# A change to a kernel

A Trainium2 kernel in raw Bass for eight cores. Each change is traced through the code before it is run; then its result is given, and at the end why.

## The inputs

From the reference program:

~~~python
kernel_name = 'mk_seq_postln_d1_jaxref_r4_db0c2b'
~~~

The reference program's inputs, by name, type and shape, before any split over the cores:

~~~text
L0_attn_hidden_states: float32 [2, 2048, 512]
L0_attn_Wq: float32 [512, 512]
L0_attn_bq: float32 [512]
L0_attn_Wk: float32 [256, 512]
L0_attn_bk: float32 [256]
L0_attn_Wv: float32 [256, 512]
L0_attn_bv: float32 [256]
L0_attn_Wo: float32 [512, 512]
L0_attn_bo: float32 [512]
L0_attn_rand_matrix: float32 [16, 32]
L0_ffn_gate_W_packed: int32 [4096, 256]
L0_ffn_gate_scales: float32 [4096, 16]
L0_ffn_up_W_packed: int32 [4096, 256]
L0_ffn_up_scales: float32 [4096, 16]
L0_ffn_down_W_packed: int32 [512, 2048]
L0_ffn_down_scales: float32 [512, 128]
~~~

## The kernel

This version passes the check below. Parts that the changes do not touch are left out, as marked.

~~~python
from contextlib import ExitStack
import concourse.bass as bass
from concourse import mybir
ALU = mybir.AluOpType
ACT = mybir.ActivationFunctionType
AX = mybir.AxisListType
F32 = mybir.dt.float32
# ... lines 8 to 13 stand in the diff
HEADS = 16
KV_HEADS = 8
GROUP = HEADS // KV_HEADS
D = HID // HEADS
E = D // 2
BATCH = 2
SEQ = 2048
TOKENS = BATCH * SEQ
MLP = 4096
TB = TOKENS // CORES
QUARTERS = SEQ // TB
TT = TB // P
KT = HID // P
KVW = KV_HEADS * D
QKV = HID + 2 * KVW
HALF_HEADS = HEADS // 2
HALF_ROWS = TB // 2
QK_JOBS = (KVW + HID) // P
JOBS_OF = (range(0, 4), range(4, 6))
NORM_HEADS = KV_HEADS + HEADS
FIRST_HEADS = KV_HEADS + HALF_HEADS
UNITS = 2 * TT
CH = 512
CHUNKS = MLP // CH
NT = CH // P
UC = 512
UNIT_KINDS = (("hidden", 0), ("hidden", 1), ("hidden", 2), ("down", 0), ("hidden", 3), ("down", 1))
UPC = len(UNIT_KINDS)
ALL_UNITS = CHUNKS * UPC
UW = 2 * UC
WBUF = UPC * 2 * UW
# ... lines 45 to 47 left out
FFN_SCALE = 256.0
INTER_SCALE = 0.25
G_SCALE = X1_SCALE * FFN_SCALE
FP4_BITS = 2.0 ** 14
LN_EPS = 1e-5
NORM_EPS = 1e-6
TWO_PI = 6.283185307179586
HALF_TURN = 3.1415925
ROUND = 1.5 * 2.0 ** 23
GELU_C = 0.7978845608028654
# ... lines 58 to 63 stand in the diff
C_BIAS = C_SIGN + 1
C_END = C_BIAS + QK_JOBS
BOTH = ((0, HALF_ROWS), (HALF_ROWS, TB))
STEPS = ([(0, lo, hi) for lo, hi in BOTH] + [(c, 0, TB) for c in range(1, CHUNKS - 1)] +
         [(CHUNKS - 1, lo, hi) for lo, hi in BOTH])
TURNS = [(c, nt, lo, hi) for c, lo, hi in STEPS for nt in range(NT)]
LAST = len(TURNS)
# ... lines 71 to 73 left out
    return max(t for t, (c, _, lo, hi) in enumerate(TURNS) if c == chunk and (row is None or lo <= row < hi))
def unit_of(chunk, kind, n):
    return chunk * UPC + UNIT_KINDS.index((kind, n))
def units_of_turn(turn):
    return UNIT_PLAN.get(turn, ())
class Own:
    def __init__(self, eng, sem):
        self.eng, self.sem, self.n = eng, sem, 0
    def tick(self, ins):
        ins.then_inc(self.sem, 1)
        self.n += 1
    def wait(self, but=0):
        self.eng.wait_ge(self.sem, self.n - but)
    def done(self, ins):
        self.tick(ins)
        self.wait()
def build(nc, xblk, x_rows, wqkv_d, wo_d, r_d, consts_d, bv_d, bo_d, table_d, codes_d, scales_d, out):
    with ExitStack() as ctx:
        def sb(name, cols, dt=F32):
            return ctx.enter_context(nc.sbuf_tensor(name, [P, cols], dt))
        def sem(name):
            return ctx.enter_context(nc.semaphore(name))
        def carve(t, off, cols, dt=F32):
            size = 2 if t.dtype == F16 else 4
            nbytes = cols * (2 if dt in (F16, U16) else 4)
            v = t[:, off // size:(off + nbytes) // size]
            return v if t.dtype == dt else v.bitcast(dt)
        WCOLS = QKV // 2
        PART = KT * WCOLS
        ZA = sb("zone_a", HALF_HEADS * KV_HEADS * TT * D)
        ZB = sb("zone_b", QK_JOBS * 3 * TB)
        ZC = sb("zone_c", 2 * 2 * PART, F16)
        ZD = sb("zone_d", 4 * HALF_HEADS * KV_HEADS * E)
        W0 = sb("weights_0", WBUF, F16)
        XT = sb("x_transposed", 2 * KT * TB, F16)
# ... lines 109 to 122 stand in the diff
                     ("turns", 2 * FIRST_HEADS * E))
        MISC = sb("misc", sum(n for _, n in misc_cols))
        part_of, at = {}, 0
        for name, n in misc_cols:
            part_of[name] = MISC[:, at:at + n]
            at += n
        cst, bv, bo, stat = (part_of[n] for n in ("cst", "bv", "bo", "stat"))
        biases, scratch, turns = (part_of[n] for n in ("biases", "scratch", "turns"))
        rdir = part_of["rdir"]
        norms = part_of["norms"].rearrange("p (t n) -> p t n", t=TT)
        score = part_of["score"].rearrange("p (u n) -> p u n", u=UNITS)
# ... lines 134 to 141 stand in the diff
        weights = [W0[:, :], carve(ZA, 0, WBUF, F16), carve(ZB, 0, WBUF, F16)]
        wqkv = ZC[:, :].rearrange("p (c h k n) -> p c h k n", c=2, h=2, k=KT)
        zbuf = carve(ZC, 0, 2 * TB).rearrange("p (b n) -> p b n", b=2)
        gelu = carve(ZC, 8 * TB, 2 * TB).rearrange("p (b n) -> p b n", b=2)
        inter32 = carve(ZC, 16 * TB, 2 * TB).rearrange("p (b n) -> p b n", b=2)
        dif = ZD[:, :].rearrange("p (u n) -> p u n", u=4)
        inter = carve(ZD, 0, NT * 2 * TB, F16).rearrange("p (s h n) -> p s h n", s=NT, h=2)
        xt = XT[:, :].rearrange("p (h k n) -> p h k n", h=2, k=KT)
# ... lines 150 to 158 stand in the diff
            return slice(0, FIRST_HEADS) if half == 0 else slice(FIRST_HEADS, NORM_HEADS)
        def unit_weights(u, half):
            base = ((u % UPC) * 2 + half) * UW
            return weights[(u // UPC) % 3][:, base:base + UW]
        def hidden_weight(c, m, kt, half, nt):
            base = (kt % 2) * UC + (kt // 2 * 2 + m) * P
            return unit_weights(unit_of(c, "hidden", nt), half)[:, base:base + P]
        def down_weight(c, nt, half):
            return unit_weights(unit_of(c, "down", nt // 2), half)[:, (nt % 2) * UC:(nt % 2 + 1) * UC]
        def two(t, n, cols):
            return t[:, (n % 2) * cols:(n % 2 + 1) * cols]
# ... lines 170 to 179 stand in the diff
        biases_loaded = sem("out_biases_loaded")
        wo_loaded, rows_loaded, rows_biased = sem("wo_loaded"), sem("rows_loaded"), sem("rows_biased")
        codes_loaded = [sem(f"codes_loaded_{b}") for b in range(2)]
        scales_loaded = [sem(f"scales_loaded_{b}") for b in range(2)]
        zeroed = sem("zeroed")
        x_hi, x_lo = sem("x_hi"), sem("x_lo")
        wqkv_hi, wqkv_lo = sem("wqkv_hi"), sem("wqkv_lo")
        prepared = sem("prepared")
        job_ready, rotated = sem("job_ready"), sem("rotated")
        value_ready, value_used = sem("value_ready"), sem("value_used")
# ... lines 190 to 197 stand in the diff
        sum_ready = sem("sum_ready")
# ... lines 199 to 205 stand in the diff
        inter_ready, inter_hi, inter_lo = sem("inter_ready"), sem("inter_hi"), sem("inter_lo")
        down_ready = sem("down_ready")
        out_ready, out_written = sem("out_ready"), sem("out_written")
        own_sem, own_dq_sem = sem("vector_own"), sem("vector_own_dequant")
        block = ctx.enter_context(nc.Block())
# ... lines 211 to 244 stand in the diff
        @block.sync
        def _(sp):
            def load_weights(c, k):
                sp.dma_start(wraw[:, c, k, :], wqkv_d[c, k]).then_inc(wraw_loaded[c][k], 16)
            for k in range(KT):
                sp.dma_start(xs[:, k, :], xblk[:, k * TB:(k + 1) * TB]).then_inc(x_loaded[k], 16)
                load_weights(0, k)
# ... lines 252 to 271 stand in the diff
                sp.dma_start(out[rt * P:(rt + 1) * P, :], rows[:, rt, :]).then_inc(out_written, 16)
            sp.wait_ge(out_written, 16 * TT)
        @block.gpsimd
        def _(pool):
            def x_low(k):
                pool.wait_ge(x_hi, k + 1)
                nc.gpsimd.tensor_tensor(xt[:, 1, k, :], xs[:, k, :], xt[:, 0, k, :], ALU.subtract).then_inc(x_lo, 1)
            def rows_bias(rt):
                if rt == 0:
# ... lines 281 to 309 stand in the diff
                act.wait_ge(wraw_loaded[c][k], 16)
                nc.scalar.activation(wqkv[:, c, 0, k, :], wraw[:, c, k, :], ACT.Copy, scale=W_SCALE).then_inc(wqkv_hi, 1)
            def square(k):
                act.wait_ge(job_ready, k + 1)
                nc.scalar.activation(squares[:, k, :], job[k], ACT.Square, bias=biases[:, k:k + 1]).then_inc(squared, 1)
            def root(half):
                act.wait_ge(norm_summed, half + 1)
                heads = head_slice(half)
                nc.scalar.activation(norms[:, :, heads],
# ... lines 319 to 335 stand in the diff
                nc.scalar.activation(ot[:, rt % 2, :], row_bank[rt], ACT.Copy).then_inc(ot_ready, 1)
            def keep_high(rt):
                act.wait_ge(tr_ready, rt + 1)
                nc.scalar.activation(xt[:, 0, :, rt * P:(rt + 1) * P], row_bank[rt].rearrange("p (k n) -> p k n", k=KT),
                                     ACT.Copy, scale=X1_SCALE).then_inc(x1_hi, 1)
# ... lines 341 to 349 stand in the diff
                if u % UPC == 0:
                    if chunk == 1:
                        act.wait_ge(sum_ready, TT // 2)
                    elif chunk == 2:
                        act.wait_ge(sum_ready, TT)
                    elif chunk >= 3:
                        act.wait_ge(down_ready, downs_before(last_turn(chunk - 3) + 1))
                nc.scalar.activation(unit_weights(u, 0), two(W32, u, UW), ACT.Copy).then_inc(weight_hi, 1)
            def gate_square(t):
                _, _, lo, hi = TURNS[t]
                act.wait_ge(gate_ready, t + 1)
                ge(act, inter_ready, t - 1)
                nc.scalar.activation(zbuf[:, t % 2, lo:hi], gate[t % 2][:, lo:hi], ACT.Square,
                                     scale=GELU_A ** 0.5 / G_SCALE).then_inc(gate_squared, 1)
            def tanh(t):
                _, _, lo, hi = TURNS[t]
                act.wait_ge(z_ready, t + 1)
                nc.scalar.activation(zbuf[:, t % 2, lo:hi], zbuf[:, t % 2, lo:hi], ACT.Tanh,
                                     scale=GELU_C / G_SCALE).then_inc(tanh_ready, 1)
            def inter_high(t):
                _, nt, lo, hi = TURNS[t]
                act.wait_ge(inter_ready, t + 1)
                ge(act, down_ready, downs_before(t - NT + 1))
                nc.scalar.activation(inter[:, nt, 0, lo:hi], inter32[:, t % 2, lo:hi], ACT.Copy).then_inc(inter_hi, 1)
            for k in range(KT):
                act.wait_ge(x_loaded[k], 16)
                nc.scalar.activation(xt[:, 0, k, :], xs[:, k, :], ACT.Copy).then_inc(x_hi, 1)
                weights_high(0, k)
            steps = {"square": square, "root": root, "sine": sine, "rescore": rescore, "turned": turned,
                     "keep_high": keep_high, "narrow": narrow, "whi": weight_high,
                     "weights_high": lambda k: weights_high(1, k), "prepared": lambda _: act.wait_ge(prepared, 2)}
            for step, n in SCALAR_ORDER:
                steps[step](n)
# ... lines 383 to 397 stand in the diff
            own_dq = Own(dve, own_dq_sem)
            def weights_low(c, k):
                dve.wait_ge(wqkv_hi, c * KT + k + 1)
                nc.vector.scalar_tensor_tensor(wqkv[:, c, 1, k, :], wraw[:, c, k, :], W_SCALE, wqkv[:, c, 0, k, :],
                                               ALU.mult, ALU.subtract).then_inc(wqkv_lo, 1)
            def prepare(_):
                dve.wait_ge(constants_loaded, 16 * 2)
                nc.vector.tensor_scalar(biases, cst[:, C_BIAS:C_END], W_SCALE, None, ALU.mult).then_inc(prepared, 1)
                nc.vector.tensor_scalar(rdir[:, 4 * E:], rdir[:, 4 * E:], cst[:, C_SIGN:C_SIGN + 1], None,
                                        ALU.mult).then_inc(prepared, 1)
                dve.wait_ge(prepared, 2)
            def rotate(k):
# ... lines 410 to 416 left out
            def value(pair):
# ... lines 418 to 420 left out
                nc.vector.scalar_tensor_tensor(
                    val[:, 2 * pair:2 * pair + 2, :], value_bank[pair].rearrange("p (t n) -> p t n", t=2), 1.0 / W_SCALE,
                    bv.unsqueeze(1).to_broadcast([P, 2, KVW]), ALU.mult, ALU.add).then_inc(value_used, 1)
            def norm_inverse(half):
                dve.wait_ge(norm_ready, half + 1)
                r = norms[:, :, head_slice(half)]
                own.done(nc.vector.tensor_scalar(r, r, NORM_EPS * W_SCALE, TWO_PI, ALU.max, ALU.mult))
                nc.vector.reciprocal(r, r).then_inc(norm_used, 1)
            def normalise(n):
                half, tiles = (0, slice(2 * n, 2 * n + 2)) if n < 2 else (1, slice(0, TT))
                bank_ = feat[half][n % 2]
# ... lines 432 to 450 stand in the diff
                of_pair = lambda base: stat[:, base + pair.start:base + pair.stop]
                y, t, v4 = of_pair(36), of_pair(40), of_pair(32)
                own.done(nc.vector.tensor_scalar(v4, var, LN_EPS, 4.0, ALU.add, ALU.mult))
                own.tick(nc.vector.tensor_scalar(t.bitcast(I32), v4.bitcast(I32), 1, None, ALU.logical_shift_right))
                own.tick(nc.vector.tensor_scalar(of_pair(44), var, LN_EPS, 16.0, ALU.add, ALU.mult))
                own.wait(but=1)
                own.tick(nc.vector.tensor_scalar(y.bitcast(I32), t.bitcast(I32), -1.0, RSQRT_SEED, ALU.mult, ALU.add))
                own.tick(nc.vector.tensor_scalar(of_pair(48), var, LN_EPS, 64.0, ALU.add, ALU.mult))
                own.wait()
                for v in (48, 44, 32):
                    for rt in pair:
                        y, t = stat[:, 36 + rt:37 + rt], stat[:, 40 + rt:41 + rt]
                        if v != 48:
                            own.wait(but=1)
                        own.tick(nc.vector.tensor_scalar(t, y, y, stat[:, v + rt:v + rt + 1], ALU.mult, ALU.mult))
                    for rt in pair:
                        y, t = stat[:, 36 + rt:37 + rt], stat[:, 40 + rt:41 + rt]
                        own.wait(but=1)
                        own.tick(nc.vector.scalar_tensor_tensor(y, t, -3.0, y, ALU.add, ALU.mult))
            def moments(rt, psum, scale):
                own.done(nc.vector.scalar_tensor_tensor(rows[:, rt, :], psum, scale, rows[:, rt, :], ALU.mult, ALU.add))
                own.done(nc.vector.bn_stats(stat[:, 6 * rt:6 * rt + 6], rows[:, rt, :]))
                nc.vector.memset(scratch, 0.0)
                own.done(nc.vector.bn_aggr(stat[:, 24 + 2 * rt:26 + 2 * rt], stat[:, 6 * rt:6 * rt + 6]))
            def standardise(rt):
                return nc.vector.tensor_scalar(rows[:, rt, :], rows[:, rt, :], stat[:, 24 + 2 * rt:25 + 2 * rt],
                                               stat[:, 36 + rt:37 + rt], ALU.subtract, ALU.mult)
# ... lines 478 to 484 stand in the diff
                    own.wait(but=1 - rt % 2)
                    standardise(rt).then_inc(x1_ready, 1)
            def second_moments(half):
                pair = (2 * half, 2 * half + 1)
                for rt in pair:
                    t = last_turn(CHUNKS - 1, rt * P)
                    dve.wait_ge(down_ready, downs_before(t) + rt - TURNS[t][2] // P + 1)
                    own.tick(nc.vector.scalar_tensor_tensor(rows[:, rt, :], down[rt], 1.0 / (INTER_SCALE * FFN_SCALE),
                                                            rows[:, rt, :], ALU.mult, ALU.add))
                for rt in pair:
                    own.wait(but=1)
                    own.tick(nc.vector.bn_stats(stat[:, 6 * rt:6 * rt + 6], rows[:, rt, :]))
                for rt in pair:
                    own.wait(but=1)
                    own.tick(nc.vector.bn_aggr(stat[:, 24 + 2 * rt:26 + 2 * rt], stat[:, 6 * rt:6 * rt + 6]))
                own.wait()
            def second_norm(half):
                inverse_root(half)
                for rt in (2 * half, 2 * half + 1):
                    own.wait(but=1 - rt % 2)
                    standardise(rt).then_inc(out_ready, 1)
            def keep_low(rt):
                dve.wait_ge(x1_hi, rt + 1)
                nc.vector.scalar_tensor_tensor(
# ... lines 509 to 543 stand in the diff
                for step, n in VECTOR_EARLY.get(t, ()):
                    steps[step](n)
                _, _, lo, hi = TURNS[t]
                b = t % 2
                units = units_of_turn(t)
                dve.wait_ge(gate_squared, t + 1)
                nc.vector.scalar_tensor_tensor(zbuf[:, b, lo:hi], zbuf[:, b, lo:hi], 1.0, gate[b][:, lo:hi],
# ... lines 551 to 556 stand in the diff
                dve.wait_ge(up_ready, t + 1)
                ge(dve, inter_lo, t - 1)
                nc.vector.scalar_tensor_tensor(inter32[:, b, lo:hi], up[b][:, lo:hi], 0.5 * INTER_SCALE / G_SCALE ** 2,
# ... lines 560 to 567 stand in the diff
        def _(pe):
            def warm_up(_):
# ... lines 570 to 579 stand in the diff
                for kt in range(KT):
                    pe.wait_ge(x_lo, kt + 1)
                    pe.wait_ge(wqkv_lo, part * KT + kt + 1)
                    for k in JOBS_OF[part]:
# ... lines 584 to 589 left out
            def project_values(pair):
                if pair == 0:
                    pe.wait_ge(wqkv_lo, 2 * KT)
# ... lines 593 to 600 left out
            def sum_squares(half):
                for s in JOBS_OF[half]:
                    pe.wait_ge(squared, s + 1)
                    for tt in range(TT):
                        at = tt * NORM_HEADS + 4 * s
# ... lines 606 to 608 left out
            def directions(n):
                half, tt = divmod(n, TT)
                if tt == 0:
                    pe.wait_ge(prepared, 2)
# ... lines 613 to 615 left out
                for s in JOBS_OF[half]:
                    at = (tt % per_bank) * width + (s - JOBS_OF[half].start) * 4 * E
# ... lines 618 to 621 left out
                last.then_inc(feat_ready, 1)
            def sum_heads(rt):
                half, quarter = divmod(rt, 2)
                if rt == 0:
# ... lines 626 to 631 stand in the diff
                    for g in range(KV_HEADS):
                        last = nc.tensor.matmul(
                            row_bank[rt].rearrange("p (k h j) -> p k h j", k=KT, h=KT)[:, :, h, :],
                            prod[half][:, quarter * KT + h, g, :, :].rearrange("p t d -> p (t d)"), ident,
# ... lines 636 to 645 left out
            def turn_x1(rt):
                pe.wait_ge(x1_ready, rt + 1)
                for kt in range(KT):
                    lo = (kt // 2) * 2 * P + kt % 2
                    last = nc.tensor.transpose(row_bank[rt][:, kt * P:(kt + 1) * P], rows[:, rt, lo:lo + 2 * P - 1:2], ident)
                last.then_inc(tr_ready, 1)
            def hidden(ps, m, t):
                c, nt, lo, hi = TURNS[t]
# ... lines 654 to 658 left out
            def down_product(t):
                c, nt, lo, hi = TURNS[t]
                pe.wait_ge(weight_lo, unit_of(c, "down", nt // 2) + 1)
                pe.wait_ge(inter_lo, t + 1)
                for rt in range(lo // P, hi // P):
                    for a, h in HALVES:
                        last = nc.tensor.matmul(down[rt], inter[:, nt, a, rt * P:(rt + 1) * P], down_weight(c, nt, h),
# ... lines 666 to 672 stand in the diff
            for t in range(LAST):
                for step, n in TENSOR_EARLY.get(t, ()):
                    steps[step](n)
                c, nt, lo, hi = TURNS[t]
# ... lines 677 to 682 stand in the diff
                for step, n in TENSOR_BETWEEN.get(t, ()):
                    steps[step](n)
                if t >= 2:
# ... lines 686 to 719 stand in the diff
TENSOR_EARLY = {1: [("project_o", 3)]}
TENSOR_BETWEEN = {3: [("turn_x1", 2), ("turn_x1", 3)]}
FIRST_UNITS = 6
UNIT_PLAN = {}
# ... lines 724 to 727 left out
ROW_SHAPE = (BATCH, TT, HEADS // TT, QUARTERS, SEQ // HEADS // QUARTERS, HID)
# ... lines 729 to 753 left out
    rt = a["attn_rand_matrix"].T
# ... lines 755 to 758 left out
    x_rows = x.reshape(ROW_SHAPE).transpose(0, 3, 1, 2, 4, 5).reshape(CORES, TT, P, HID)
# ... lines 760 to 795 left out
~~~

## The check

Each version is built for the chip and then run in the instruction-level simulator with its race detector on. The run must end, and the outputs must be finite and agree with the reference within bounds. A version can fail by a data race, a semaphore race, a deadlock, NaN or inf, wrong values, a read of memory that it has not written, or a refusal by the build. The simulator fills memory that was never written with NaN and refuses most reads of bytes that still belong to an earlier tile.

## Change 1, to the kernel above

~~~diff
--- before.py
+++ after.py
@@ -8,6 +8,8 @@
 F16 = mybir.dt.float16
 I32 = mybir.dt.int32
 U16 = mybir.dt.uint16
+U8 = mybir.dt.uint8
+F8 = mybir.dt.float8e5
 P = 128
 CORES = 8
 HID = 512
@@ -58,6 +60,9 @@
 GELU_A = 0.044715
 RSQRT_SEED = float(0x5F3759DF - (2 << 23) - (1 << 31))
 WARM_UPS = 10
+PAIRS = HALF_HEADS * KV_HEADS
+SCORE_SCALE = -2.0 * GROUP / D
+SCORE_SHIFT = GROUP * E / D / SCORE_SCALE
 C_IDENT = 0
 C_ONES4 = C_IDENT + P
 C_SIGN = C_ONES4 + 4
@@ -109,14 +114,14 @@
         WO = sb("wo_rows", KT * HID)
         XROWS = sb("rows", TT * HID)
         TAB = sb("rotary_table", 2 * TB)
-        ANG = sb("angles", TT * NORM_HEADS * E)
+        ANG = sb("angles", 512 + TT * KV_HEADS * E)
         V = sb("values", TT * KVW)
         OT = sb("o_transposed", 2 * KT * P)
         CODES = sb("code_ring", 2 * UC, I32)
         SCL = sb("scale_ring", 2 * UC)
-        C16 = sb("codes16", 2 * UC, U16)
-        BITS = sb("fp4_bits", 2 * UW, U16)
-        SIGN = sb("fp4_sign", UW, U16)
+        C8 = sb("codes8", 2 * UC, U8)
+        BITS = sb("fp4_bits", 2 * UW, U8)
+        SIGN = sb("fp4_sign", UW, U8)
         W32 = sb("weights32", 2 * UW)
         misc_cols = (("cst", C_END), ("rdir", 2 * 4 * E), ("bv", KVW), ("bo", HID), ("norms", TT * NORM_HEADS),
                      ("score", UNITS * HALF_HEADS * KV_HEADS), ("stat", 56), ("biases", QK_JOBS), ("scratch", 1),
@@ -134,8 +139,7 @@
         ident = cst[:, C_IDENT:C_IDENT + P]
         wraw = carve(ZA, 0, 2 * PART).rearrange("p (c k n) -> p c k n", c=2, k=KT)
         xs = carve(ZA, 8 * PART, KT * TB).rearrange("p (k n) -> p k n", k=KT)
-        ring32 = ([carve(ZA, at, 2 * TB) for at in (0, 8 * TB, 8 * PART, 8 * PART + 8 * TB)] +
-                  [carve(ZC, at, 2 * TB) for at in (0, 8 * TB)])
+        ring32 = [carve(ZB, 8 * TB * k, 2 * TB) for k in range(QK_JOBS)]
         squares = carve(ZB, QK_JOBS * 8 * TB, QK_JOBS * TB).rearrange("p (s n) -> p s n", s=QK_JOBS)
         prod = [carve(z, 0, HALF_HEADS * KV_HEADS * TT * D).rearrange("p (h g t d) -> p h g t d", h=HALF_HEADS,
                                                                     g=KV_HEADS, t=TT) for z in (ZA, ZB)]
@@ -150,9 +154,7 @@
         wo = WO[:, :].rearrange("p (k n) -> p k n", k=KT)
         rows = XROWS[:, :].rearrange("p (t n) -> p t n", t=TT)
         tab = TAB[:, :].rearrange("p (c n) -> p c n", c=2)
-        first_angles = TT * FIRST_HEADS * E
-        ang = [ANG[:, 0:first_angles].rearrange("p (t n) -> p t n", t=TT),
-               ANG[:, first_angles:].rearrange("p (t n) -> p t n", t=TT)]
+        key_angles = ANG[:, 512:].rearrange("p (t n) -> p t n", t=TT)
         val = V[:, :].rearrange("p (t n) -> p t n", t=TT)
         ot = OT[:, :].rearrange("p (b n) -> p b n", b=2)
         def head_slice(half):
@@ -170,10 +172,11 @@
         def by_nibble(v):
             return v.rearrange("p (n c) -> p n c", n=2)
         bank = [ctx.enter_context(nc.psum_tensor(f"bank{b}", [P, 512], F32))[:, :] for b in range(8)]
-        job, value_bank, norm_bank = bank[0:4] + bank[2:4], bank[4:6], bank[6]
-        feat = (bank[0:2], bank[7:8])
-        row_bank = bank[4:8]
-        gate, up, down = bank[0:2], bank[2:4], bank[4:8]
+        job, value_bank, norm_bank = bank[0:4] + bank[0:2], bank[2:4], bank[6]
+        feat = (bank[4:6], bank[7:8])
+        score_bank = bank[3]
+        row_bank = bank[0:2] + bank[6:8]
+        gate, up, down = bank[4:6], bank[2:4], row_bank
         x_loaded = [sem(f"x_loaded_{k}") for k in range(KT)]
         wraw_loaded = [[sem(f"wraw_loaded_{c}_{k}") for k in range(KT)] for c in range(2)]
         constants_loaded, table_loaded = sem("constants_loaded"), sem("table_loaded")
@@ -190,8 +193,7 @@
         squared = sem("squared")
         norm_summed, norm_ready, norm_used = sem("norm_summed"), sem("norm_ready"), sem("norm_inverted")
         feat_ready, feat_used = sem("feat_ready"), sem("feat_used")
-        ang_ready = sem("ang_ready")
-        dif_ready, dif_ready_pool, dif_used = sem("dif_ready"), sem("dif_ready_pool"), sem("dif_used")
+        dif_ready, dif_used = sem("dif_ready"), sem("dif_used")
         sin_ready, sin2_ready = sem("sin_ready"), sem("sin2_ready")
         score_ready = sem("score_ready")
         prod_ready, prod_ready_pool = sem("prod_ready"), sem("prod_ready_pool")
@@ -199,7 +201,7 @@
         ot_ready = sem("ot_ready")
         att_ready, x1_ready, tr_ready = sem("att_ready"), sem("x1_ready"), sem("tr_ready")
         x1_hi, x1_lo = sem("x1_hi"), sem("x1_lo")
-        c16_ready, w32_ready = sem("c16_ready"), sem("w32_ready")
+        c8_ready, w32_ready = sem("c8_ready"), sem("w32_ready")
         weight_hi, weight_lo = sem("weight_hi"), sem("weight_lo")
         gate_ready, up_ready = sem("gate_ready"), sem("up_ready")
         gate_squared, z_ready, tanh_ready = sem("gate_squared"), sem("z_ready"), sem("tanh_ready")
@@ -211,34 +213,20 @@
         def ge(eng, semaphore, value):
             if value > 0:
                 eng.wait_ge(semaphore, value)
-        def products(eng, own_nc, n, done):
+        def raw_score(u):
+            if u in POOL_UNITS:
+                return score[:, u, :]
+            at = DVE_UNITS.index(u)
+            return score_bank[:, at * PAIRS:(at + 1) * PAIRS]
+        def product_operands(n):
             rt, tt = divmod(n, TT)
             half, quarter = divmod(rt, 2)
-            eng.wait_ge(score_ready, half * TT + tt + 1)
-            eng.wait_ge(value_used, tt // 2 + 1)
             shape = [P, HALF_HEADS // 2, KV_HEADS, D]
-            lo = quarter * (HALF_HEADS // 2)
-            hi = lo + HALF_HEADS // 2
-            own_nc.tensor_tensor(
-                prod[half][:, lo:hi, :, tt, :],
-                score[:, half * TT + tt, :].rearrange("p (h g) -> p h g", g=KV_HEADS)[:, lo:hi, :].unsqueeze(3)
-                .to_broadcast(shape),
-                val[:, tt, :].rearrange("p (g d) -> p g d", d=D).unsqueeze(1).to_broadcast(shape),
-                ALU.mult).then_inc(done, 1)
-        def difference(eng, own_nc, u, done):
-            half, tt = divmod(u, TT)
-            eng.wait_ge(ang_ready, tt // 2 + 1 if half == 0 else 3)
-            ge(eng, dif_used, u - 3)
-            first = KV_HEADS * E if half == 0 else 0
-            shape = [P, HALF_HEADS, KV_HEADS, E]
-            own_nc.tensor_tensor(
-                dif[:, u % 4, :].rearrange("p (h g e) -> p h g e", h=HALF_HEADS, g=KV_HEADS),
-                ang[half][:, tt, first:first + HALF_HEADS * E].rearrange("p (h e) -> p h e", e=E).unsqueeze(2)
-                .to_broadcast(shape),
-                ang[0][:, tt, 0:KV_HEADS * E].rearrange("p (g e) -> p g e", e=E).unsqueeze(1).to_broadcast(shape),
-                ALU.subtract).then_inc(done, 1)
-        def differences_by(pool, below):
-            return sum(1 for u in range(below) if (u in POOL_DIFFERENCES) == pool)
+            heads = slice(quarter * (HALF_HEADS // 2), (quarter + 1) * (HALF_HEADS // 2))
+            return (prod[half][:, heads, :, tt, :],
+                    raw_score(half * TT + tt).rearrange("p (h g) -> p h g", g=KV_HEADS)[:, heads, :].unsqueeze(3)
+                    .to_broadcast(shape),
+                    val[:, tt, :].rearrange("p (g d) -> p g d", d=D).unsqueeze(1).to_broadcast(shape))
         def products_by(pool, below):
             order = [n for step, n in (POOL_ORDER if pool else VECTOR_ORDER) if step == "product"]
             return max(i + 1 for i, n in enumerate(order) if n < below)
@@ -252,20 +240,19 @@
             sp.dma_start(cst, consts_d).then_inc(constants_loaded, 16)
             sp.dma_start(rdir, r_d).then_inc(constants_loaded, 16)
             sp.dma_start(TAB[:, :], table_d).then_inc(table_loaded, 16)
+            def load_unit(u):
+                ge(sp, c8_ready, u - 1)
+                sp.dma_start(two(CODES, u, UC), codes_d[u]).then_inc(codes_loaded[u % 2], 16)
+                ge(sp, w32_ready, u - 1)
+                sp.dma_start(two(SCL, u, UC), scales_d[u]).then_inc(scales_loaded[u % 2], 16)
+            load_unit(0)
             for k in range(KT):
                 load_weights(1, k)
             sp.dma_start(bv, bv_d.partition_broadcast(P)).then_inc(biases_loaded, 16)
             sp.dma_start(bo, bo_d.partition_broadcast(P)).then_inc(biases_loaded, 16)
-            def load_unit(u):
-                ge(sp, c16_ready, u - 1)
-                sp.dma_start(two(CODES, u, UC), codes_d[u]).then_inc(codes_loaded[u % 2], 16)
-                ge(sp, w32_ready, u - 1)
-                sp.dma_start(two(SCL, u, UC), scales_d[u]).then_inc(scales_loaded[u % 2], 16)
-            load_unit(0)
-            load_unit(1)
+            sp.dma_start(rows, x_rows.rearrange("t p n -> p t n")).then_inc(rows_loaded, 16)
             sp.dma_start(WO[:, :], wo_d).then_inc(wo_loaded, 16)
-            sp.dma_start(rows, x_rows.rearrange("t p n -> p t n")).then_inc(rows_loaded, 16)
-            for u in range(2, ALL_UNITS):
+            for u in range(1, ALL_UNITS):
                 load_unit(u)
             for rt in range(TT):
                 sp.wait_ge(out_ready, rt + 1)
@@ -281,29 +268,17 @@
                     pool.wait_ge(biases_loaded, 16 * 2)
                     pool.wait_ge(rows_loaded, 16)
                 nc.gpsimd.tensor_tensor(rows[:, rt, :], rows[:, rt, :], bo, ALU.add).then_inc(rows_biased, 1)
-            def weight_low(u):
-                pool.wait_ge(weight_hi, u + 1)
-                nc.gpsimd.tensor_tensor(unit_weights(u, 1), two(W32, u, UW), unit_weights(u, 0),
-                                        ALU.subtract).then_inc(weight_lo, 1)
-            def inter_low(t):
-                _, nt, lo, hi = TURNS[t]
-                pool.wait_ge(inter_hi, t + 1)
-                nc.gpsimd.tensor_tensor(inter[:, nt, 1, lo:hi], inter32[:, t % 2, lo:hi], inter[:, nt, 0, lo:hi],
-                                        ALU.subtract).then_inc(inter_lo, 1)
             for k in range(KT):
                 x_low(k)
-            steps = {"dif": lambda u: difference(pool, nc.gpsimd, u, dif_ready_pool), "wlo": weight_low, "rows_bias": rows_bias,
-                     "product": lambda n: products(pool, nc.gpsimd, n, prod_ready_pool)}
+            def product(n):
+                rt, tt = divmod(n, TT)
+                pool.wait_ge(score_ready, POOL_UNITS.index(rt // 2 * TT + tt) + 1)
+                pool.wait_ge(value_used, tt // 2 + 1)
+                to, scores, values = product_operands(n)
+                nc.gpsimd.tensor_tensor(to, scores, values, ALU.mult).then_inc(prod_ready_pool, 1)
+            steps = {"rows_bias": rows_bias, "product": product}
             for step, n in POOL_ORDER:
                 steps[step](n)
-            for t in range(LAST):
-                for step, n in POOL_EARLY.get(t, ()):
-                    steps[step](n)
-                for u in units_of_turn(t)[:1]:
-                    weight_low(u)
-                inter_low(t)
-                for u in units_of_turn(t)[1:]:
-                    weight_low(u)
         @block.scalar
         def _(act):
             def weights_high(c, k):
@@ -319,17 +294,14 @@
                                      norm_bank[:, 0:TT * NORM_HEADS].rearrange("p (t n) -> p t n", t=TT)[:, :, heads],
                                      ACT.Sqrt).then_inc(norm_ready, 1)
             def sine(u):
-                if u in POOL_DIFFERENCES:
-                    act.wait_ge(dif_ready_pool, differences_by(True, u + 1))
-                else:
-                    act.wait_ge(dif_ready, differences_by(False, u + 1))
+                act.wait_ge(dif_ready, u + 1)
                 nc.scalar.activation(dif[:, u % 4, :], dif[:, u % 4, :], ACT.Sin, scale=HALF_TURN).then_inc(sin_ready, 1)
                 act.wait_ge(sin_ready, u + 1)
                 nc.scalar.activation(dif[:, u % 4, :], dif[:, u % 4, :], ACT.Square).then_inc(sin2_ready, 1)
             def rescore(u):
                 act.wait_ge(dif_used, u + 1)
-                nc.scalar.activation(score[:, u, :], score[:, u, :], ACT.Copy, bias=float(GROUP * E / D),
-                                     scale=-2.0 * GROUP / D).then_inc(score_ready, 1)
+                nc.scalar.activation(score[:, u, :], score[:, u, :], ACT.Copy,
+                                     bias=SCORE_SHIFT).then_inc(score_ready, 1)
             def turned(rt):
                 act.wait_ge(sum_ready, rt + 1)
                 ge(act, att_ready, rt - 1)
@@ -341,9 +313,9 @@
             def narrow(u):
                 act.wait_ge(codes_loaded[u % 2], 16 * (u // 2 + 1))
                 ge(act, w32_ready, u - 1)
-                nc.scalar.activation(two(C16, u, UC),
-                                     two(CODES, u, UC).bitcast(U16).rearrange("p (n two) -> p n two", two=2)[:, :, 0],
-                                     ACT.Copy).then_inc(c16_ready, 1)
+                nc.scalar.activation(two(C8, u, UC),
+                                     two(CODES, u, UC).bitcast(U8).rearrange("p (n four) -> p n four", four=4)[:, :, 0],
+                                     ACT.Copy).then_inc(c8_ready, 1)
             def weight_high(u):
                 act.wait_ge(w32_ready, u + 1)
                 chunk = u // UPC
@@ -383,15 +355,18 @@
             for t in range(LAST):
                 for step, n in SCALAR_EARLY.get(t, ()):
                     steps[step](n)
-                for u in units_of_turn(t):
+                units = units_of_turn(t)
+                for u in units:
                     narrow(u)
                 gate_square(t)
-                for u in units_of_turn(t - 1):
+                for u in units_of_turn(t - 1)[-1:]:
                     weight_high(u)
                 tanh(t)
                 for step, n in SCALAR_BETWEEN.get(t, ()):
                     steps[step](n)
                 inter_high(t)
+                for u in units[:-1]:
+                    weight_high(u)
         @block.vector
         def _(dve):
             own = Own(dve, own_sem)
@@ -432,19 +407,48 @@
                 count = tiles.stop - tiles.start
                 dve.wait_ge(norm_used, half + 1)
                 dve.wait_ge(feat_ready, 2 * n + 2 if half == 0 else 2 * TT)
-                mine = ang[half][:, tiles, :].rearrange("p t n -> p (t n)")
+                mine = ANG[:, 0:512] if half == 0 else bank_
                 heads = head_slice(half)
                 own.done(nc.vector.tensor_tensor(
                     mine.rearrange("p (t h e) -> p t h e", t=count, e=E),
                     bank_.rearrange("p (t h e) -> p t h e", t=count, e=E),
                     norms[:, tiles, heads].unsqueeze(3).to_broadcast([P, count, heads.stop - heads.start, E]), ALU.mult))
                 own.done(nc.vector.tensor_scalar(turns, mine, ROUND, None, ALU.add))
-                nc.vector.scalar_tensor_tensor(mine, turns, ROUND, mine, ALU.subtract, ALU.subtract).then_inc(ang_ready, 1)
-                dve.wait_ge(ang_ready, n + 1)
+                if half == 0:
+                    by_tile = [v.rearrange("p (t n) -> p t n", t=count) for v in (turns, mine, bank_)]
+                    keys, queries = slice(0, KV_HEADS * E), slice(KV_HEADS * E, FIRST_HEADS * E)
+                    own.tick(nc.vector.scalar_tensor_tensor(
+                        key_angles[:, tiles, :], by_tile[0][:, :, keys], ROUND, by_tile[1][:, :, keys],
+                        ALU.subtract, ALU.subtract))
+                    own.tick(nc.vector.scalar_tensor_tensor(
+                        by_tile[2][:, :, queries], by_tile[0][:, :, queries], ROUND, by_tile[1][:, :, queries],
+                        ALU.subtract, ALU.subtract))
+                else:
+                    own.tick(nc.vector.scalar_tensor_tensor(mine, turns, ROUND, mine, ALU.subtract, ALU.subtract))
+                own.wait()
+            def difference(u):
+                half, tt = divmod(u, TT)
+                ge(dve, dif_used, u - 3)
+                if half == 0:
+                    queries = feat[0][tt // 2].rearrange("p (t n) -> p t n", t=2)[:, tt % 2, KV_HEADS * E:]
+                else:
+                    queries = feat[1][0].rearrange("p (t n) -> p t n", t=TT)[:, tt, :]
+                shape = [P, HALF_HEADS, KV_HEADS, E]
+                nc.vector.tensor_tensor(
+                    dif[:, u % 4, :].rearrange("p (h g e) -> p h g e", h=HALF_HEADS, g=KV_HEADS),
+                    queries.rearrange("p (h e) -> p h e", e=E).unsqueeze(2).to_broadcast(shape),
+                    key_angles[:, tt, :].rearrange("p (g e) -> p g e", e=E).unsqueeze(1).to_broadcast(shape),
+                    ALU.subtract).then_inc(dif_ready, 1)
             def scores(u):
                 dve.wait_ge(sin2_ready, u + 1)
-                nc.vector.tensor_reduce(score[:, u, :], dif[:, u % 4, :].rearrange("p (n e) -> p n e", e=E),
+                nc.vector.tensor_reduce(raw_score(u), dif[:, u % 4, :].rearrange("p (n e) -> p n e", e=E),
                                         AX.X, ALU.add).then_inc(dif_used, 1)
+            def product(n):
+                rt, tt = divmod(n, TT)
+                dve.wait_ge(dif_used, rt // 2 * TT + tt + 1)
+                dve.wait_ge(value_used, tt // 2 + 1)
+                to, scores, values = product_operands(n)
+                nc.vector.scalar_tensor_tensor(to, scores, SCORE_SHIFT, values, ALU.add, ALU.mult).then_inc(prod_ready, 1)
             def inverse_root(half):
                 pair = range(2 * half, 2 * half + 2)
                 var = stat[:, 24:32].rearrange("p (t two) -> p t two", two=2)[:, pair.start:pair.stop, 1]
@@ -478,7 +482,7 @@
             def add_attention(rt):
                 dve.wait_ge(rows_biased, rt + 1)
                 dve.wait_ge(att_ready, rt + 1)
-                moments(rt, row_bank[rt], 1.0)
+                moments(rt, row_bank[rt], SCORE_SCALE)
             def first_norm(half):
                 inverse_root(half)
                 for rt in (2 * half, 2 * half + 1):
@@ -509,35 +513,46 @@
                     xt[:, 1, :, rt * P:(rt + 1) * P], row_bank[rt].rearrange("p (k n) -> p k n", k=KT), X1_SCALE,
                     xt[:, 0, :, rt * P:(rt + 1) * P], ALU.mult, ALU.subtract).then_inc(x1_lo, 1)
             def decode(u):
-                dve.wait_ge(c16_ready, u + 1)
+                dve.wait_ge(c8_ready, u + 1)
                 ge(dve, w32_ready, u - 1)
-                bits = two(BITS, u, UW)
-                for nib in range(2):
-                    shift = 9 - 4 * nib
-                    cols = slice(nib * UC, (nib + 1) * UC)
-                    own_dq.tick(nc.vector.tensor_scalar(bits[:, cols], two(C16, u, UC), shift, 0x0E00,
-                                                        ALU.logical_shift_left, ALU.bitwise_and))
-                    own_dq.tick(nc.vector.tensor_scalar(SIGN[:, cols], two(C16, u, UC), shift + 3, 0x8000,
-                                                        ALU.logical_shift_left, ALU.bitwise_and))
+                pairs = two(C8, u, UC).bitcast(U16)
+                bits, sign = two(BITS, u, UW).bitcast(U16), SIGN[:, :].bitcast(U16)
+                low, high = slice(0, UC // 2), slice(UC // 2, UC)
+                own_dq.tick(nc.vector.tensor_scalar(bits[:, low], pairs, 1, 0x0E0E,
+                                                    ALU.logical_shift_left, ALU.bitwise_and))
+                own_dq.tick(nc.vector.tensor_scalar(sign[:, low], pairs, 4, 0x8080,
+                                                    ALU.logical_shift_left, ALU.bitwise_and))
+                own_dq.tick(nc.vector.tensor_scalar(bits[:, high], pairs, 3, 0x0E0E,
+                                                    ALU.logical_shift_right, ALU.bitwise_and))
+                own_dq.tick(nc.vector.tensor_scalar(sign[:, high], pairs, 0, 0x8080,
+                                                    ALU.logical_shift_right, ALU.bitwise_and))
                 own_dq.wait()
-                own_dq.tick(nc.vector.tensor_tensor(bits, bits, SIGN[:, :], ALU.bitwise_or))
+                own_dq.tick(nc.vector.tensor_tensor(bits, bits, sign, ALU.bitwise_or))
             def rescale(u):
                 own_dq.wait()
                 dve.wait_ge(scales_loaded[u % 2], 16 * (u // 2 + 1))
                 ge(dve, weight_lo, u - 1)
                 nc.vector.scalar_tensor_tensor(
-                    by_nibble(two(W32, u, UW)), by_nibble(two(BITS, u, UW).bitcast(F16)), FP4_BITS * FFN_SCALE,
+                    by_nibble(two(W32, u, UW)), by_nibble(two(BITS, u, UW).bitcast(F8)), FP4_BITS * FFN_SCALE,
                     two(SCL, u, UC).unsqueeze(1).to_broadcast([P, 2, UC]), ALU.mult, ALU.mult).then_inc(w32_ready, 1)
             def dequantise(u):
                 decode(u)
                 rescale(u)
+            def weight_low(u):
+                dve.wait_ge(weight_hi, u + 1)
+                nc.vector.tensor_tensor(unit_weights(u, 1), two(W32, u, UW), unit_weights(u, 0),
+                                        ALU.subtract).then_inc(weight_lo, 1)
+            def inter_low(t):
+                _, nt, lo, hi = TURNS[t]
+                dve.wait_ge(inter_hi, t + 1)
+                nc.vector.tensor_tensor(inter[:, nt, 1, lo:hi], inter32[:, t % 2, lo:hi], inter[:, nt, 0, lo:hi],
+                                        ALU.subtract).then_inc(inter_lo, 1)
             nc.vector.memset(W0[:, 0:TB], 0.0).then_inc(zeroed, 1)
             steps = {"rotate": rotate, "value": value, "norm_inverse": norm_inverse, "norm": normalise, "scores": scores,
-                     "product": lambda n: products(dve, nc.vector, n, prod_ready), "prepare": prepare,
-                     "dif": lambda u: difference(dve, nc.vector, u, dif_ready),
+                     "product": product, "prepare": prepare, "dif": difference,
                      "weights_low_0": lambda k: weights_low(0, k), "weights_low_1": lambda k: weights_low(1, k),
                      "add": add_attention, "ln": first_norm,
-                     "keep_low": keep_low, "dq": dequantise, "ln2_moments": second_moments, "ln2": second_norm}
+                     "keep_low": keep_low, "dq": dequantise, "wlo": weight_low, "ln2_moments": second_moments, "ln2": second_norm}
             for step, n in VECTOR_ORDER:
                 steps[step](n)
             for t in range(LAST):
@@ -551,6 +566,8 @@
                                                ALU.add, ALU.mult).then_inc(z_ready, 1)
                 for u in units[:1]:
                     decode(u)
+                for u in units_of_turn(t - 1)[-1:]:
+                    weight_low(u)
                 dve.wait_ge(tanh_ready, t + 1)
                 own.done(nc.vector.scalar_tensor_tensor(gelu[:, b, lo:hi], zbuf[:, b, lo:hi], 1.0, gate[b][:, lo:hi],
                                                         ALU.add, ALU.mult))
@@ -560,8 +577,11 @@
                                                gelu[:, b, lo:hi], ALU.mult, ALU.mult).then_inc(inter_ready, 1)
                 for u in units[:1]:
                     rescale(u)
+                inter_low(t)
                 for u in units[1:]:
-                    dequantise(u)
+                    decode(u)
+                    weight_low(u - 1)
+                    rescale(u)
             for step, n in VECTOR_EARLY[LAST]:
                 steps[step](n)
         @block.tensor
@@ -570,10 +590,6 @@
                 pe.wait_ge(zeroed, 1)
                 for _ in range(WARM_UPS):
                     nc.tensor.matmul(bank[7], W0[:, 0:P], W0[:, 0:TB], start=True, stop=True)
-            def keep_warm(n):
-                pe.wait_ge(value_used, 1)
-                for _ in range(n):
-                    nc.tensor.matmul(bank[4], xt[:, 0, 0, 0:P], xt[:, 0, 0, :], start=True, stop=True)
             def project_heads(part):
                 if part == 1:
                     pe.wait_ge(rotated, len(JOBS_OF[0]))
@@ -626,6 +642,8 @@
                     pe.wait_ge(value_used, 2)
                 if rt == 2:
                     pe.wait_ge(norm_ready, 2)
+                if rt == 3:
+                    pe.wait_ge(dif_ready, UNITS)
                 ge(pe, prod_ready, products_by(False, (rt + 1) * TT))
                 ge(pe, prod_ready_pool, products_by(True, (rt + 1) * TT))
                 for h in range(KT):
@@ -666,7 +684,7 @@
                                                 start=(c == 0 and nt == 0 and a + h == 0),
                                                 stop=(c == CHUNKS - 1 and nt == NT - 1 and a == 1))
                     last.then_inc(down_ready, 1)
-            steps = {"warm": warm_up, "keep_warm": keep_warm, "heads": project_heads, "values": project_values, "norms": sum_squares,
+            steps = {"warm": warm_up, "heads": project_heads, "values": project_values, "norms": sum_squares,
                      "directions": directions, "sum": sum_heads, "project_o": project_o, "turn_x1": turn_x1}
             for step, n in TENSOR_ORDER:
                 steps[step](n)
@@ -677,6 +695,10 @@
                 pe.wait_ge(weight_lo, unit_of(c, "hidden", nt) + 1)
                 if nt == 0:
                     pe.wait_ge(x1_lo, hi // P)
+                if t == 0:
+                    pe.wait_ge(dif_ready, UNITS)
+                if t == 1:
+                    ge(pe, prod_ready, products_by(False, 4 * TT))
                 ge(pe, inter_ready, t - 1)
                 hidden(gate[t % 2], 0, t).then_inc(gate_ready, 1)
                 hidden(up[t % 2], 1, t).then_inc(up_ready, 1)
@@ -686,34 +708,36 @@
                     down_product(t - 2)
             down_product(LAST - 2)
             down_product(LAST - 1)
-POOL_DIFFERENCES = (1, 2, 3, 4, 5, 6)
-POOL_ORDER = [("dif", 1), ("dif", 2), ("dif", 3), ("product", 0), ("product", 1),
-              ("product", 6), ("rows_bias", 0), ("rows_bias", 1), ("dif", 4), ("dif", 5), ("dif", 6), ("rows_bias", 2), ("rows_bias", 3),
-              ("product", 8), ("product", 12), ("product", 9), ("product", 10), ("product", 13), ("product", 14),
-              ("product", 15), ("wlo", 0), ("wlo", 1), ("wlo", 2), ("wlo", 3), ("wlo", 4)]
-POOL_EARLY = {1: [("wlo", 5)]}
-SCALAR_ORDER = ([("weights_high", k) for k in range(KT)] + [("prepared", 0)] +
-                [("square", 0), ("square", 1), ("square", 2), ("square", 3), ("root", 0), ("sine", 0), ("sine", 1),
-                 ("rescore", 0), ("square", 4), ("square", 5), ("sine", 2), ("rescore", 1), ("sine", 3),
-                 ("rescore", 2), ("rescore", 3), ("root", 1), ("narrow", 0),
-                 ("narrow", 1), ("sine", 4), ("turned", 0), ("sine", 5), ("rescore", 4), ("sine", 6), ("sine", 7),
-                 ("rescore", 5), ("turned", 1), ("rescore", 6), ("rescore", 7), ("whi", 0), ("narrow", 2),
-                 ("whi", 1), ("narrow", 3), ("keep_high", 0), ("keep_high", 1), ("turned", 2), ("whi", 2),
-                 ("narrow", 4), ("turned", 3), ("whi", 3), ("narrow", 5), ("whi", 4)])
+POOL_TILES = (0, 1)
+POOL_UNITS = tuple(u for u in range(UNITS) if u % TT in POOL_TILES)
+DVE_UNITS = tuple(u for u in range(UNITS) if u % TT not in POOL_TILES)
+POOL_ORDER = [("rows_bias", 0), ("rows_bias", 1), ("rows_bias", 2), ("rows_bias", 3), ("product", 0), ("product", 4),
+              ("product", 1), ("product", 5), ("product", 8), ("product", 12), ("product", 9), ("product", 13)]
+SCALAR_ORDER = ([("prepared", 0), ("narrow", 0), ("whi", 0), ("square", 0), ("square", 1), ("square", 2), ("square", 3)] +
+                [("root", 0)] + [("weights_high", k) for k in range(KT)] +
+                [("sine", 0), ("sine", 1), ("rescore", 0), ("sine", 2), ("rescore", 1), ("sine", 3),
+                 ("square", 4), ("square", 5), ("narrow", 1), ("root", 1), ("whi", 1), ("narrow", 2), ("sine", 4),
+                 ("turned", 0), ("sine", 5),
+                 ("rescore", 4), ("sine", 6), ("rescore", 5), ("sine", 7), ("turned", 1),
+                 ("keep_high", 0), ("keep_high", 1), ("whi", 2), ("narrow", 3),
+                 ("whi", 3), ("narrow", 4), ("turned", 2), ("whi", 4), ("narrow", 5), ("turned", 3)])
 SCALAR_EARLY = {1: [("whi", 5)]}
 SCALAR_BETWEEN = {2: [("keep_high", 2), ("keep_high", 3)]}
-VECTOR_ORDER = ([("weights_low_0", k) for k in range(KT)] + [("prepare", 0)] + [("weights_low_1", k) for k in range(KT)] +
-                [("rotate", k) for k in range(4)] +
-                [("norm_inverse", 0), ("norm", 0), ("dif", 0), ("norm", 1),
-                 ("value", 0), ("scores", 0), ("scores", 1), ("rotate", 4), ("rotate", 5), ("scores", 2), ("value", 1),
-                 ("scores", 3), ("product", 2), ("product", 3), ("norm_inverse", 1), ("norm", 2),
-                 ("product", 4), ("product", 5), ("product", 7), ("dif", 7), ("scores", 4), ("dq", 0), ("scores", 5), ("scores", 6), ("scores", 7), ("product", 11), ("dq", 1),
-                 ("add", 0), ("add", 1), ("ln", 0), ("dq", 2), ("keep_low", 0), ("keep_low", 1), ("dq", 3), ("dq", 4), ("dq", 5)])
-VECTOR_EARLY = {0: [("add", 2)], 1: [("add", 3)], 2: [("ln", 1)],
+VECTOR_ORDER = ([("weights_low_0", k) for k in range(KT)] + [("prepare", 0), ("dq", 0), ("wlo", 0)] +
+                [("rotate", k) for k in range(4)] + [("weights_low_1", k) for k in range(KT)] +
+                [("norm_inverse", 0), ("norm", 0), ("dif", 0), ("dif", 1), ("norm", 1), ("dif", 2), ("value", 0), ("scores", 0),
+                 ("dif", 3), ("scores", 1), ("value", 1), ("scores", 2), ("product", 2), ("product", 6), ("scores", 3),
+                 ("rotate", 4), ("rotate", 5), ("product", 3), ("product", 7), ("norm_inverse", 1),
+                 ("norm", 2), ("dif", 4), ("dif", 5), ("dif", 6), ("dif", 7), ("dq", 1), ("scores", 4), ("scores", 5),
+                 ("wlo", 1), ("scores", 6),
+                 ("product", 10), ("product", 14), ("scores", 7), ("product", 11), ("product", 15),
+                 ("add", 0), ("add", 1), ("ln", 0), ("dq", 2), ("keep_low", 0), ("keep_low", 1),
+                 ("wlo", 2), ("dq", 3), ("wlo", 3), ("dq", 4), ("wlo", 4), ("dq", 5)])
+VECTOR_EARLY = {0: [("add", 2)], 1: [("wlo", 5), ("add", 3)], 2: [("ln", 1)],
                 3: [("keep_low", 2), ("keep_low", 3)], LAST - 1: [("ln2_moments", 0)],
                 LAST: [("ln2", 0), ("ln2_moments", 1), ("ln2", 1)]}
-TENSOR_ORDER = ([("warm", 0), ("heads", 0), ("norms", 0), ("values", 0)] + [("directions", n) for n in range(TT)] +
-                [("heads", 1), ("values", 1), ("norms", 1), ("keep_warm", 13)] +
+TENSOR_ORDER = ([("warm", 0), ("heads", 0), ("norms", 0)] + [("directions", n) for n in range(TT)] +
+                [("values", 0), ("values", 1), ("heads", 1), ("norms", 1)] +
                 [("directions", n) for n in range(TT, 2 * TT)] +
                 [("sum", 0), ("sum", 1), ("project_o", 0), ("project_o", 1), ("sum", 2), ("turn_x1", 0), ("turn_x1", 1),
                  ("sum", 3), ("project_o", 2)])
~~~

### Trace

1. Hunks in diff order.
- Header: `U8`, `F8`, `PAIRS` = 64, `SCORE_SCALE` and `SCORE_SHIFT` are new.
- Buffers: `ANG` is resized; `C16` becomes byte-wide `C8`; `BITS` and `SIGN` become U8. `ring32` moves from ZA/ZC to ZB; `key_angles` replaces `ang`.
- PSUM: job on banks 0-3 and 0-1, values 2-3, feat 4-5 and 7, `score_bank` 3, `row_bank` 0, 1, 6, 7, gate 4-5, up 2-3.
- Semaphores: `ang_ready` and `dif_ready_pool` go; `c16_ready` becomes `c8_ready`.
- Helpers: `raw_score` and `product_operands` replace `products`; `difference` moves to Vector.
- Sync: `load_unit(0)` is issued earlier and `load_unit(1)` later.
- GpSimd: loses differences, `weight_low` and `inter_low`.
- Scalar: `rescore` drops its scale, `narrow` is byte-wide, `weight_high` is placed differently in turns.
- Vector: new `normalise`, `difference`, `product`, `decode`, `weight_low`, `inter_low`.
- Tensor: `keep_warm` is removed; there are new waits in `sum_heads` and turns 0 and 1.
- Order tables: all are rewritten; `("whi", 0)` and `("dq", 0)` move near the front.

2. Decode arithmetic. A byte holds two nibbles. Low nibble: shift left 1, mask 0x0E, so magnitude bits 0-2 land in bits 1-3; sign bit 3 shifted by 4 lands in bit 7. High nibble: magnitude bits 4-6 shifted right 3 land in 1-3, and bit 7 is masked in place. Does packing two bytes in a U16 leak bits across? Masks 0x0E0E and 0x8080 discard the carried bits. The old form put the magnitude at 0x0E00 in fp16; its top byte is the float8e5 pattern, so `FP4_BITS` still fits. `BITS` per unit is 1024 bytes, 512 U16, split 256 and 256 as `low` and `high`. This closes.

3. Score algebra. The old score was raw times -2G/D plus GE/D. The new one is raw + `SCORE_SHIFT`, with `SCORE_SCALE` applied in `moments(rt, row_bank[rt], SCORE_SCALE)`. The product of the two constants is GE/D. Pool units get the shift in `rescore`, Vector units in `product`. POOL_UNITS are (0, 1, 4, 5); the `rescore` order is 0, 1, 4, 5, matching `POOL_UNITS.index(...)+1` as 1 to 4. Closed.

4. Bank 3. It holds job 3, then value pair 1, then scores of units 2, 3, 6, 7 at columns 0 to 255, then `up` of turn 1. Vector order has `("value", 1)` before `("scores", 2)`, and the unit that writes bank 3 first is 2. Turn 1 waits `ge(pe, prod_ready, products_by(False, 4 * TT))`, after product 15, the last reader. For value pair 0 on bank 2, `pe.wait_ge(wqkv_lo, 2 * KT)` comes after Vector's rotates 0-3, which precede `weights_low_1`. Squares 2 and 3 are awaited by `norms` 0. Closed.

5. Banks 4, 5, 7. `difference` reads queries from them. Gate turn 0 waits `dif_ready` 8, and `sum_heads(3)` on bank 7 waits the same. Bank 6 for rt 2 keeps `norm_ready` 2. Bank 0 for rt 0 follows products 2 and 3; product 3 comes after rotates 4 and 5 on Vector, and Tensor's own `norms` 1 has awaited the squares. Closed.

6. Possible deadlock around unit 1. Scalar: narrow 1, root 1, whi 1, narrow 2, sine 4. `whi 1` needs `w32_ready` 2 from `dq 1`. Vector reaches `dq 1` after `norm` 2 and difs 4-7, which need root 1 (already issued), directions 4-7 and `dif_used` 4, given by scores 3. `scores 4` comes after `dq 1` and awaits sine 4. No cycle. For unit 2, `dq 2` follows `ln 0`; keep_high 0 and 1 need `turn_x1`, which follows `sum 2`, which needs product 11 and Pool's 8 and 9. These are all issued earlier. Closed.

7. Zones. `ring32` occupies ZB bytes 0 to 48*TB, and `squares` begins there at `QK_JOBS * 8 * TB`; they are disjoint. Products of rt 2 overwrite ZB only after half-1 scores, which depend on every direction. Products of rt 0 overwrite `wraw` only after scores 0, and `weights_low_1` precedes that on Vector. Closed.

8. W0, weight buffer 0. Vector runs `nc.vector.memset(W0[:, 0:TB], 0.0).then_inc(zeroed, 1)`; TB = 4096/8 = 512 columns. Tensor's `warm_up` waits `zeroed` 1 and reads `W0[:, 0:P]` and `W0[:, 0:TB]` ten times; none of those matmuls increments anything. Next, `weight_high(0)` writes `unit_weights(0, 0)`: base = 0, columns 0 to 1023 of `weights[0]`, which is W0. Columns 0 to 511 are both read by Tensor and written by Scalar.

9. What orders `whi 0` behind the warm-up? Before the change `whi 0` stood after `("turned", 1)` and the rescores, whose `sum_ready` waits came from Tensor after the warm-up. Now it is the third entry: `prepared`, `narrow 0`, `whi 0`. The waits Scalar has passed by then:
- `x_loaded` and `wraw_loaded[0]`: DMA only.
- `prepared` 2: Vector, after `constants_loaded`.
- `codes_loaded[0]` 16: DMA. `ge(act, w32_ready, -1)` waits for nothing.
- `w32_ready` 1: Vector's `rescale(0)`.
- `if u % UPC == 0` with chunk 0 takes no branch, so there is no wait.

10. Does Vector carry a Tensor dependence into `w32_ready` 1? Ahead of `dq 0` it runs the memset, `weights_low(0, k)` on `wqkv_hi` and `prepare`. `dq 0` awaits `c8_ready` 1 and `scales_loaded[0]`; `ge(dve, weight_lo, -1)` is void. `rotate` 0, the first step reading `job`, comes after `dq 0` and `wlo 0`. Sync's `load_unit(0)` has no engine wait either. No path from Tensor reaches Scalar before `whi 0`. The first Tensor-derived wait on Scalar is `act.wait_ge(job_ready, k + 1)` in `square`, issued after `whi 0`.

11. Could ordinary timing excuse it? The warm-up would usually end first, as `whi 0` trails several loads. The Trainium skill's overview page says the engines run in parallel and synchronise only through semaphores, so earliness is not an order. The pair is a write after read with no semaphore chain, on every schedule. `wlo 0` writes columns 1024 to 2047, outside the warmed range, so only `whi 0` conflicts.

12. Turn loop. In turn t, Scalar's `inter_high(t)` precedes `whi` of `units[:-1]`, and Vector's `inter_low(t)` precedes `decode(u)`, `weight_low(u - 1)`. With two units, `weight_low(first)` waits for `whi(first)`, issued after `inter_high(t)`, which needs only `inter_ready`. No cycle appears. The last unit's low part comes in turn t+1 after Scalar's `gate_square`; it agrees with `units_of_turn(t - 1)[-1:]` on both sides.

13. Weighing. Arithmetic, PSUM hand-overs and wait cycles close. The W0 overlap between the warm-up matmuls and `whi 0` is unordered whatever the timing, so the forecast is a data race reported early in the run.

Verdict before the run: it fails with a data race (chance of passing: 7 in 100).

### Result

The version failed with a data race.

~~~text
RaceCondition: Single-core race (core 0)
WRITE(weights_0) without proper synchronization with prior op READ(weights_0) which is PE instruction #10, but this WRITE is only synchronized with PE instructions through #0.
Prior Instruction I-2385 :  PE Matmult out=[dt.float32@bank7_set:[[512, 128], [1, 512]]] in=[dt.float16@weights_0_set:[[12288, 128], [1, 512]], dt.float16@weights_0_set:[[12288, 128], [1, 128]]] start_tensor_calc=True stop_tensor_calc=True tile_size=(128, 128) tile_position=(0, 0) 
Current Instruction I-330 : ACT Activation wait:S[w32_ready]>=1 out=[dt.float16@weights_0_set:[[12288, 128], [1, 1024]]] in=[dt.float32@weights32_set:[[2048, 128], [1, 1024]], 0, 1, 0] func=ActivationFunctionType.Copy  update:S[weight_hi]++1
~~~

## Trying a fix

Steps 8 to 10 found this fault: PE instruction #10 is the last warm-up read of `weights_0`, the Activation waiting for `w32_ready` 1 is `whi 0`, and its PE order stops at #0. The last warm-up must signal Scalar before that write.

~~~diff
--- before.py
+++ after.py
@@ -185,5 +185,5 @@
         codes_loaded = [sem(f"codes_loaded_{b}") for b in range(2)]
         scales_loaded = [sem(f"scales_loaded_{b}") for b in range(2)]
-        zeroed = sem("zeroed")
+        zeroed, warmed = sem("zeroed"), sem("warmed")
         x_hi, x_lo = sem("x_hi"), sem("x_lo")
         wqkv_hi, wqkv_lo = sem("wqkv_hi"), sem("wqkv_lo")
@@ -318,4 +318,6 @@
                                      ACT.Copy).then_inc(c8_ready, 1)
             def weight_high(u):
+                if u == 0:
+                    act.wait_ge(warmed, 1)
                 act.wait_ge(w32_ready, u + 1)
                 chunk = u // UPC
@@ -590,5 +592,6 @@
                 pe.wait_ge(zeroed, 1)
                 for _ in range(WARM_UPS):
-                    nc.tensor.matmul(bank[7], W0[:, 0:P], W0[:, 0:TB], start=True, stop=True)
+                    last = nc.tensor.matmul(bank[7], W0[:, 0:P], W0[:, 0:TB], start=True, stop=True)
+                last.then_inc(warmed, 1)
             def project_heads(part):
                 if part == 1:
~~~

The tenth warm-up matmul raises `warmed`, and matmuls complete in order, so `whi 0` follows all ten reads. The warm-up needs only Vector's first memset, so no wait cycle arises. One semaphore is added where the change dropped two. The remaining risk is a second fault in the moved banks or order tables that the early race hid; the traced hand-overs there make a pass likely. Chance of passing: 85 in 100.

The patched version failed with a data race.

~~~text
RaceCondition: Single-core race (core 0)
WRITE(bank3) without proper synchronization with prior op READ(bank3) which is DVE instruction #44, but this WRITE is only synchronized with DVE instructions through #41.
Prior Instruction I-1051 : DVE TensorScalarPtr wait:S[value_ready]>=2 out=[dt.float32@values_set+512:[[1024, 128], [1, 512]]] in=[dt.float32@bank3_set:[[512, 128], [1, 512]], 0.00390625, dt.float32@misc_set+267:[[2218, 128], [0, 2], [1, 256]]] op0=AluOpType.mult reverse0=False op1=AluOpType.add reverse1=False apply_transpose=False is_tensor_scalar_addr=False is_scalar_tensor_tensor=True is_tensor_tensor_scan=False negate_second_output=False  update:S[value_used]++1
[cut]
~~~

### A second try, on top of the first

The first fault is gone; one that it hid now shows. The message is cut before naming the writer. The prior DVE instruction is `value 1`, reading `bank3` in raising `value_used` to 2. By `VECTOR_ORDER`, the next writer is `scores 2`: `raw_score(2)` is now `score_bank`, bank 3. It waits only for `sin2_ready` 3. `sine 2` follows `rescore 0`, which waited for `dif_used` 1 from `scores 0`; `dif 3`, `scores 1` and `value 1` come later, which fits #41 against #44. Vector's program order alone is no completion. Step 4 relied on it. Moving these scores to bank 3 set the fault off. Before its first score write there, Vector must wait for `value_used` 2. Later score writes follow that wait, in other columns, so one wait suffices.

~~~diff
--- before.py
+++ after.py
@@ -444,4 +444,6 @@
             def scores(u):
                 dve.wait_ge(sin2_ready, u + 1)
+                if u == DVE_UNITS[0]:
+                    dve.wait_ge(value_used, 2)
                 nc.vector.tensor_reduce(raw_score(u), dif[:, u % 4, :].rearrange("p (n e) -> p n e", e=E),
                                         AX.X, ALU.add).then_inc(dif_used, 1)
~~~

Unit 2 is the first score in bank 3, and the new wait makes it follow the completed read of `value 1`. That instruction precedes `scores 2` on Vector and needs nothing from it, so no deadlock arises. Scores 3, 6 and 7 use separate columns. The risk is another reuse within one engine, hidden so far, or a race in the left-out rotation lines. The printed waits cover the other pairs, which favours a pass. Chance of passing: 80 in 100.

The patched version passed the check.

The run confirms both waits together under the check; the patched version was not run on a chip. The second message is cut before its writer, which the try inferred; the pass with that one added wait bears out `scores 2`. The patch removes both reported faults and keeps the change's orders, giving up the overlap of `whi 0` with the warm-up and any overlap of `scores 2` with `value 1`. The first try's "must signal Scalar" is too strong: pointing the memset and the warm-up matmuls at a buffer written only after them would also do.

## Why change 1 failed

Two rules decide. Engines are ordered only through semaphores, by the Trainium skill's overview page; in the passing kernel `whi` 0 stood behind `turned`, whose `sum_ready` waits follow the warm-up on Tensor. Within one engine, issue order is not completion: the check, as the second run shows, wants a wait or an explicit drain between a read of a bank and a later write to the same columns of it. Before the change the scores went to `score[:, u, :]` in SBUF, so Vector never wrote them over bank 3.

Not run on a chip: the value written by `whi 0` does not depend on the warm-up, and only a warm-up product in bank 7 could change. No printed line reads it before directions reuse the bank, though their start flags are left out. So for this pair likely only the checker objects. The same likely holds for the bank 3 pair: Vector runs its queue strictly in order, and there a later write follows an earlier read, so the second wait may do no more than satisfy the check.

The trace in hindsight. The forecast was right, by steps 8 to 10: no Tensor count reaches Scalar before `whi 0`.

Step 4 is false where it closes bank 3: it took Vector's issue order, `("value", 1)` before `("scores", 2)`, for a hand-over. The second run failed there, which also refutes step 13's "PSUM hand-overs" among the things that close.

Step 12 is false in "which needs only `inter_ready`": `inter_high` also runs `ge(act, down_ready, downs_before(t - NT + 1))`. That wait concerns earlier down products.

Step 1 is false in "all are rewritten": `SCALAR_EARLY` and `SCALAR_BETWEEN` stand unchanged in the diff, and `TENSOR_EARLY` and `TENSOR_BETWEEN` are not in it. Nothing in the verdict rests on that.

The patched version keeps the decode, the score algebra and the order tables, so its pass bears out steps 2, 3 and 6 as far as the check reaches.

To carry over. When a write is moved earlier in an engine's order, list every earlier reader of those columns, warm-up matmuls that increment nothing included, and find the semaphore chain from each reader to the write. Do the same when a result moves to a reused buffer or PSUM bank; to pass the check, find a wait or an explicit drain between them even where reader and writer are on one engine.
